# A change to a kernel

A Trainium2 kernel in raw Bass. Each change is traced through the code before it is run; then its result is given, and at the end why.

## The inputs

From the reference program:

~~~python
kernel_name = 'mk_xattn_seq_d1_seqx_r4_64a91f'
~~~

The reference program's inputs, by name, type and shape:

~~~text
x: float32 [16, 112, 320]
ctx_2048: float32 [16, 375, 512]
fside_S_0: float32 [112]
L0_xattn_W_q: float32 [320, 320]
L0_xattn_W_k: float32 [512, 320]
L0_xattn_W_v: float32 [512, 320]
L0_xattn_W_k_ip: float32 [512, 320]
L0_xattn_W_v_ip: float32 [512, 320]
L0_xattn_W_out: float32 [320, 320]
L0_xattn_b_out: float32 [320]
~~~

## The kernel

This version passes the check below. Parts that the changes do not touch are left out, as marked.

~~~python
import concourse.bass as bass
from concourse import mybir
from concourse.alu_op_type import AluOpType as ALU
from contextlib import ExitStack
F32 = mybir.dt.float32
F16 = mybir.dt.float16
ACT = mybir.ActivationFunctionType
AX = mybir.AxisListType
B, S, C = 16, 112, 320
T, E = 375, 512
NIP = 4
TX = T - NIP
H = 20
DH = C // H
P = 128
# ... lines 16 to 22 stand in the diff
HH = H // 2
VW = DH + 1 + NIP
OW = HH * 2 * VW
EPS = 1e-12
SEM_SCALE = 0.5
W_UP = 64.0
G_DOWN = 1.0 / 64.0
Q_SCALE = DH ** -0.5
NM = 10
PIECE_Q, PIECES_K, PIECES_V, PIECES_G = 0, (1, 2, 3), (5, 7, 9), (4, 6, 8)
# ... lines 33 to 37 left out
MAKE_STEP = {0: (0, 0, 2), **{2 * k - 1 + half: (k, half, half + 1) for k in range(1, NM) for half in range(2)}}
TAKE_STEP = {2 * k + 1: k for k in range(NM)}
NX = EC + 1
PIECES_TEXT, PIECE_X = tuple(range(EC)), EC
SPLIT_STEP = {2: 0, 4: 1, 6: 2, 8: 3, 10: 4}
POOL_PIECES = (2, 3, PIECE_X)
DVE_PIECES = tuple(k for k in range(NX) if k not in POOL_PIECES)
# ... lines 45 to 52 stand in the diff
SOFT = len(SOFT_AT)
# ... lines 54 to 61 stand in the diff
    return START_ORDER.index(k) if a.n == 0 else k
def channels(j):
    return P if j < CC - 1 else CR
class Batch:
    def __init__(self, n, odd, pair):
        self.n, self.odd, self.pair = n, odd, pair
    def next(self):
        return Batch(self.n + 1, 1 - self.odd, self.pair + self.odd)
    def last(self):
        return Batch(self.n - 1, 1 - self.odd, self.pair - (1 - self.odd))
def build(nc, x, x_t, ctx_t, ip, ip_t, mask, w_q, w_k, w_v, w_k_ip, w_v_ip, w_out, b_out, out):
    scratch = nc.dram_tensor("v_ip_scratch", (B * NIP, C), F32, kind="Internal").ap()
    stack = ExitStack()
    with stack:
        def sb(name, shape, dt=F32):
            return stack.enter_context(nc.sbuf_tensor(name, shape, dt))
        def ps(name, shape):
            return stack.enter_context(nc.psum_tensor(name, shape, F32))
        def sem(name):
            return stack.enter_context(nc.semaphore(name))
        ident = sb("ident", [P, P])
        ident_16 = sb("ident_16", [P, P], F16)
# ... lines 84 to 117 left out
        k_hi = sb("k_hi", [P, CC, T], F16)
        k_lo = sb("k_lo", [P, CC, T], F16)
        q_hi = sb("q_hi", [P, CC, 2, S_PAD], F16)
        q_lo = sb("q_lo", [P, CC, 2, S_PAD], F16)
        k_st = [sb(f"k_st{i}", [P, NG, T], F16) for i in range(2)]
        q_st = [sb(f"q_st{i}", [P, NG, 2, S_PAD], F16) for i in range(2)]
        gram_hi = [sb(f"gram_hi{i}", [TC, NT, TX], F16) for i in range(2)]
        gram_lo = [sb(f"gram_lo{i}", [TC, NT, TX], F16) for i in range(2)]
        gram_2hi = sb("gram_2hi", [TC, 2, TX], F16)
# ... lines 127 to 135 stand in the diff
        half_sb = [sb(f"half_sb{i}", [S, 2, OW]) for i in range(2)]
        ip_score = [sb(f"ip_score{i}", [S, H, NIP]) for i in range(2)]
        vals = sb("vals", [S, H, VW])
        rsum = sb("rsum", [S, H])
# ... lines 140 to 151 left out
        ps_pT = ps("ps_pT", [P, 512])
        ps_gram = [ps(f"ps_gram{i}", [P, 512]) for i in range(2)]
        ps_val = ps("ps_val", [P, 512])
        ps_prep = [ps(f"ps_prep{i}", [P, 512]) for i in range(2)]
        s_w = [sem(f"s_w{i}") for i in range(4)]
        s_wq, s_wo, s_ip = sem("s_wq"), sem("s_wo"), sem("s_ip")
        s_small = sem("s_small")
        s_ctx, s_x = sem("s_ctx"), [sem(f"s_x{i}") for i in range(2)]
        s_xt = [sem(f"s_xt{i}") for i in range(2)]
        s_ctx0 = [sem(f"s_ctx0_{e}") for e in range(EC)]
        s_vip_out, s_vip_in = sem("s_vip_out"), sem("s_vip_in")
        s_kst = [sem(f"s_kst{i}") for i in range(2)]
        s_qst = [sem(f"s_qst{i}") for i in range(2)]
        s_store = sem("s_store")
        s_zero, s_const, s_qmask, s_wsplit_hi, s_wsplit_lo = (sem(n) for n in ("s_zero", "s_const", "s_qmask", "s_wsplit_hi", "s_wsplit_lo"))
        s_wk_last = sem("s_wk_last")
        s_pool_set, s_fill, s_ipsq, s_ipdiag = sem("s_pool_set"), sem("s_fill"), sem("s_ipsq"), sem("s_ipdiag")
        s_setup_pe, s_setup_ev = sem("s_setup_pe"), sem("s_setup_ev")
        s_prep, s_prep_hi, s_prep_lo, s_part_lo = sem("s_prep"), sem("s_prep_hi"), sem("s_prep_lo"), sem("s_part_lo")
        s_split_hi, s_split_lo, s_split_pool = sem("s_split_hi"), sem("s_split_lo"), sem("s_split_pool")
# ... lines 172 to 179 stand in the diff
        s_fin_exp, s_attn_hi = sem("s_fin_exp"), sem("s_attn_hi")
        s_text_out, s_fin, s_fin_ev = sem("s_text_out"), sem("s_fin"), sem("s_fin_ev")
        SETUP_BANKS = (ps_prep[0], ps_gram[0], ps_gram[1])
        block = stack.enter_context(nc.Block())
        def reached(eng, s, value):
            if not (isinstance(value, int) and value <= 0):
                eng.wait_ge(s, value)
# ... lines 187 to 190 left out
        def load_rows(eng, dst, src, s):
            eng.dma_start(dst[:, 0:CC - 1, 0:C], src[0:(CC - 1) * P, :].rearrange("(c p) n -> p c n", p=P)).then_inc(s, 16)
            eng.dma_start(dst[0:CR, CC - 1, 0:C], src[(CC - 1) * P:C, :]).then_inc(s, 16)
# ... lines 194 to 198 left out
        def q_restack(odd, terms):
            return restack(q_st[odd], (q_hi, q_hi, q_lo, q_lo), terms)
        def k_restack(odd, terms):
            return restack(k_st[odd], (k_hi, k_lo, k_hi, k_lo), terms)
        @block.sync
        def _(sp):
            def load_ctx(a):
                sp.wait_ge(s_split_hi, NX * (a.n - 1) + PIECES_TEXT[-1] + 1)
                sp.wait_ge(s_split_lo, len(DVE_PIECES) * a.n)
                sp.wait_ge(s_split_pool, len(POOL_PIECES) * a.n - 1)
                sp.dma_start(ctx_sb[:, :, :], ctx_t[a.n, :, :].rearrange("(c p) t -> p c t", p=P)).then_inc(s_ctx, 16)
            def load_xt(a):
                reached(sp, s_split_hi, NX * (a.n - 1))
                reached(sp, s_split_pool, len(POOL_PIECES) * (a.n - 1))
                sp.dma_start(xt_sb[a.odd][:, 0:CC - 1, :], x_t[a.n, 0:(CC - 1) * P, :].rearrange("(c p) s -> p c s", p=P)).then_inc(s_xt[a.odd], 16)
                sp.dma_start(xt_sb[a.odd][0:CR, CC - 1, :], x_t[a.n, (CC - 1) * P:C, :]).then_inc(s_xt[a.odd], 16)
# ... lines 215 to 237 stand in the diff
                sp.dma_start(ctx_sb[:, e, :], ctx_t[0, e * P:(e + 1) * P, :]).then_inc(s_ctx0[e], 16)
            sp.wait_ge(s_zero, 1)
            load_xt(Batch(0, 0, 0))
            sp.dma_start(ip_rows[:, :], ip[:, :]).then_inc(s_ip, 16)
            sp.dma_start(ip_T[:, :, :], ip_t.rearrange("(c p) n -> p c n", p=P)).then_inc(s_ip, 16)
            load_context_weight(sp, 2)
            load_context_weight(sp, 1)
            load_xt(Batch(1, 1, 0))
            load_ctx(Batch(1, 1, 0))
            load_context_weight(sp, 3)
            sp.dma_start(bias_sb[:, :], b_out.partition_broadcast(S)).then_inc(s_small, 16)
            sp.dma_start(mask_sb[:, :], mask.rearrange("(s a) -> s a", a=1)).then_inc(s_small, 16)
            sp.wait_ge(s_const, 3)
            stack_q(Batch(0, 0, 0), (0, 1))
# ... lines 252 to 267 stand in the diff
            for x_ in xt_sb:
                nc.gpsimd.memset(x_[:, CC - 1, :], 0.0)
            nc.gpsimd.memset(wq_sb[:, 0:CC - 1, C:CC * P], 0.0)
# ... lines 271 to 273 left out
            nc.gpsimd.memset(ident[:, :], 0.0)
# ... lines 275 to 283 left out
            for t_ in (*text_hi, *text_lo):
                nc.gpsimd.memset(t_[:, :, T:T_PAD], 0.0)
            for t_ in (q_hi, q_lo, pT_hi, pT_lo):
                nc.gpsimd.memset(t_[:, :, :, S:S_PAD], 0.0)
            for t_ in (kip_hi, kip_lo):
                nc.gpsimd.memset(t_[:, CC - 1, :, :], 0.0)
            nc.gpsimd.memset(ident_16[:, :], 0.0).then_inc(s_fill, 1)
            pool.wait_ge(s_fill, 3)
            nc.gpsimd.affine_select(out=ident_16[:, :], in_=ident_16[:, :], compare_op=ALU.not_equal, fill=1.0,
                                    base=0, pattern=[[-1, P]], channel_multiplier=1).then_inc(s_const, 1)
# ... lines 294 to 300 stand in the diff
            nc.gpsimd.memset(vip_diag[:, :, :], 0.0).then_inc(s_pool_set, 1)
            def residual(a):
                pool.wait_ge(s_x[a.odd], 16 * (a.pair + 1))
                reached(pool, s_fin_ev, NF * (a.n - 1))
                nc.gpsimd.tensor_tensor(x_bias[a.odd][:, :], x_sb[a.odd][:, :], bias_sb[:, :], ALU.add).then_inc(s_xbias, 1)
            def batch_k_ip(a):
                reached(pool, s_kst[1 - a.odd], 256 * (a.last().pair + 1))
                for k_, ip in ((k_hi, kip_hi), (k_lo, kip_lo)):
                    last = nc.gpsimd.tensor_copy(k_[:, :, TX:T], ip[:, :, :, bass.ds(a.n, 1)].rearrange("p c n a -> p c (n a)"))
                last.then_inc(s_kip, 1)
# ... lines 311 to 313 left out
            pool.wait_ge(s_pool_set, 1)
            nc.gpsimd.tensor_tensor(ip_norm[:, 2:3], ip_norm[:, 1:2], minus_half[0:B * NIP, 0:1], ALU.pow).then_inc(s_pool_set, 1)
            pool.wait_ge(s_small, 32)
            def split_lo(a, k):
                pool.wait_ge(s_split_hi, NX * a.n + k + 1)
                if k in PIECES_TEXT:
                    hi, lo = (t[a.odd][:, k, 0:T] for t in (text_hi, text_lo))
                    last = nc.gpsimd.tensor_tensor(lo, ctx_sb[:, k, :], hi, ALU.subtract)
# ... lines 322 to 332 stand in the diff
                return nc.gpsimd.tensor_tensor(vals[:, half * HH:(half + 1) * HH, :], o[:, :, 0:VW], o[:, :, VW:2 * VW], ALU.add)
            def inverse_roots(part):
# ... lines 335 to 371 stand in the diff
                        residual(b)
                    if turning and SPLIT_STEP.get(h - 4) in POOL_PIECES:
# ... lines 374 to 380 stand in the diff
            def split3(dst, parts_l, parts_r, chunks, part=None):
                n, total = 0, 3 * chunks
                for c in range(chunks):
                    for a, b_ in ((0, 0), (0, 1), (1, 0)):
                        if part is None or c in part:
                            last = nc.tensor.matmul(dst, parts_l(a, c), parts_r(b_, c), start=(n == 0), stop=(n == total - 1))
# ... lines 387 to 389 left out
            def make(a, k, banks=ps_prep, half0=0, half1=2, at=0):
                bank = banks[place(a, k) % len(banks)]
                text = (text_hi[a.odd], text_lo[a.odd])
                part = range(half0 * EC // 2, half1 * EC // 2)
# ... lines 394 to 400 left out
                if k == PIECE_TURN_G and half0 == 0:
                    pe.wait_ge(s_prep_hi, NM * a.n + place(a, PIECES_G[1]) + 1)
# ... lines 403 to 420 left out
                elif k in PIECES_G:
                    i = PIECES_G.index(k)
                    m, n0 = TROWS[i], i * TC
                    hi, lo = text
# ... lines 425 to 445 left out
            def scores(b, h):
# ... lines 447 to 450 left out
                reached(pe, s_prob, g - 1)
                reached(pe, s_ip_score, g - 1)
                nc.tensor.matmul(ps_score[h % 2][:, 0:T], q_st[b.odd][:, h // 2, h % 2, :], k_st[b.odd][:, h // 2, :],
# ... lines 454 to 499 stand in the diff
                reached(pe, s_fin_ev, NF * f.n + k)
                if k == 0:
                    pe.wait_ge(s_soft, SOFT * (f.n + 1))
                    last = nc.tensor.transpose(bank[0:H * NIP, 0:S], fprob[:, :, :].rearrange("s h n -> s (h n)"), ident[0:S, 0:S])
                elif k == 1:
                    pe.wait_ge(s_vip_in, 16 * H)
                    last = nc.tensor.matmul(bank[0:S, 0:C], fprob_T[:, :], vip_diag[:, f.n, :] if isinstance(f.n, int)
# ... lines 507 to 547 left out
            pe.wait_ge(s_prep_lo, NM)
            pe.wait_ge(s_setup_ev, 4)
            def body(b, prepare, turning, finishing):
                finish_step = FINISH_STEP if prepare else LAST_FINISH_STEP
                for h in range(H):
# ... lines 553 to 558 left out
                    elif prepare:
                        transposes(b.next(), 0)
                    if finishing and h in finish_step:
                        finish(b.last(), finish_step[h], NM * (b.n + 1) + (h // 2 if prepare else 0))
                    products(b, h)
                    if prepare and h in MAKE_STEP:
# ... lines 565 to 570 stand in the diff
        @block.scalar
        def _(act):
            def split_hi(a, k, first=False):
                if k in PIECES_TEXT:
                    if first:
                        act.wait_ge(s_ctx0[k], 16)
                    elif k == 0:
# ... lines 578 to 586 left out
            def make_hi(a, k, banks=ps_prep):
                bank = banks[place(a, k) % len(banks)]
                act.wait_ge(s_prep, NM * a.n + place(a, k) + 1)
# ... lines 590 to 600 left out
                elif k in PIECES_G:
# ... lines 602 to 610 left out
                    last = nc.scalar.activation(val[a.odd][0:m, i, :, DH + 1:VW],
                                                bank[0:m, TX - n0:T - n0].unsqueeze(1).to_broadcast([m, H, NIP]), ACT.Copy, scale=G_DOWN)
                else:
                    i = PIECES_V.index(k)
                    m = TROWS[i]
                    last = nc.scalar.activation(val[a.odd][0:m, i, :, 0:DH], bank[0:m, 0:C].rearrange("p (h d) -> p h d", d=DH),
                                                ACT.Copy, scale=1.0 / W_UP)
                last.then_inc(s_prep_hi, 1)
            def exps(b, h):
# ... lines 620 to 640 stand in the diff
                    reached(act, s_text_out, b.n - 1)
                    reached(act, s_soft, SOFT * (b.n - 2) + SOFT_ARGS)
                nc.scalar.activation(half_sb[b.odd][:, half, :], ps_val[0:S, 0:OW], ACT.Copy).then_inc(s_half, 1)
            def fin_exp(f):
                act.wait_ge(s_soft, SOFT * f.n + SOFT_ARGS)
                reached(act, s_soft, SOFT * f.n)
                nc.scalar.activation(fexp[:, :, :], fused[:, :, :], ACT.Exp).then_inc(s_fin_exp, 1)
            def attn_out(f):
                act.wait_ge(s_fin, NF * f.n + 3)
                nc.scalar.activation(attn_hi[:, :, :].rearrange("p c s -> p (c s)"), ps_prep[1][:, 0:CC * S], ACT.Copy).then_inc(s_attn_hi, 1)
# ... lines 651 to 657 left out
            def split_weight(hi, raw, s, loads):
                act.wait_ge(s, 16 * loads)
                nc.scalar.activation(hi, raw, ACT.Copy, scale=W_UP).then_inc(s_wsplit_hi, 1)
# ... lines 661 to 665 left out
            nc.scalar.activation(wk_last[:, :, 0, :], w_raw[:, :, 0, C - CR:C], ACT.Copy, scale=W_UP).then_inc(s_wk_last, 1)
# ... lines 667 to 672 left out
            act.wait_ge(s_prep_hi, place(start, PIECES_K[-1]) + 1)
            act.wait_ge(s_kip, 1)
            for dst, src in k_restack(0, (0, 2)):
                act.dma_start(dst, src).then_inc(s_kst[0], 16)
            make_hi(start, PIECES_V[0], SETUP_BANKS)
            for k in range(NX):
                split_hi(Batch(1, 1, 0), k)
# ... lines 680 to 696 stand in the diff
                        split_hi(b.next().next(), SPLIT_STEP[h])
                    if finishing and (FINISH_STEP if prepare else LAST_FINISH_STEP).get(h) == 2:
                        attn_out(b.last())
                    if h + 3 < H:
# ... lines 701 to 717 stand in the diff
                act.wait_ge(s_store, 16 * B)
            all_batches(body, tail)
        @block.vector
        def _(dve):
            def low_part(out_, psum, scale, hi):
                return nc.vector.scalar_tensor_tensor(out=out_, in0=psum, scalar=scale, in1=hi, op0=ALU.mult, op1=ALU.subtract)
            def add_part(io, psum, scale):
                return nc.vector.scalar_tensor_tensor(out=io, in0=psum, scalar=scale, in1=io, op0=ALU.mult, op1=ALU.add)
            def split_lo(a, k):
                dve.wait_ge(s_split_hi, NX * a.n + k + 1)
                if k in PIECES_TEXT:
                    hi, lo = (t[a.odd][:, k, 0:T] for t in (text_hi, text_lo))
# ... lines 730 to 733 left out
            def make_lo(a, k, banks=ps_prep):
                bank = banks[place(a, k) % len(banks)]
                dve.wait_ge(s_prep_hi, NM * a.n + place(a, k) + 1)
# ... lines 737 to 751 left out
                elif k in PIECES_G:
# ... lines 753 to 756 left out
                    g, gl, v = gram_hi[a.odd], gram_lo[a.odd], val[a.odd]
                    low_part(gl[0:m, i, n0:n0 + m], bank[0:m, 0:m], G_DOWN, g[0:m, i, n0:n0 + m]).then_inc(s_part_lo, 1)
# ... lines 759 to 767 left out
                else:
                    i = PIECES_V.index(k)
                    m = TROWS[i]
                    last = low_part(val[a.odd][0:m, i, :, VW:VW + DH], bank[0:m, 0:C].rearrange("p (h d) -> p h d", d=DH),
                                    1.0 / W_UP, val[a.odd][0:m, i, :, 0:DH])
                last.then_inc(s_prep_lo, 1)
            def minimum(b, h):
                g = H * b.n + h
# ... lines 776 to 786 stand in the diff
                dve.wait_ge(s_dual, g + 1)
                nc.vector.tensor_tensor_reduce(out=quad_junk[:, h % 2, :], in0=ps_gram[h % 2][0:S, 0:TX], in1=dual[:, h % 2, :], scale=1.0,
                                               scalar=0.0, op0=ALU.mult, op1=ALU.add,
                                               accum_out=quad[b.odd][:, h:h + 1]).then_inc(s_quad, 1)
            def norms(f, k, h0, h1):
                r, n = rsum[:, h0:h1], nrm[:, :, h0:h1]
                if k == 0:
                    return nc.vector.reciprocal(r, vals[:, h0:h1, DH])
                if k == 1:
# ... lines 796 to 809 stand in the diff
                if k:
                    reached(dve, s_soft, SOFT * f.n + k)
                if k < SOFT_NORMS:
                    if k == 0:
# ... lines 814 to 822 stand in the diff
                    last = pair(fused[:, :, :], vals[:, :, DH + 1:VW], over_ip(nrm[:, 0, :]), ALU.mult)
                elif k == 6:
                    inv = ip_inv[:, :, bass.ds(f.n, 1)].rearrange("s n b -> s b n").to_broadcast([S, H, NIP])
                    last = pair(fused[:, :, :], fused[:, :, :], inv, ALU.mult)
                elif k == 7:
                    dve.wait_ge(s_ip_score, H * (f.n + 1))
                    last = pair(fused[:, :, :], fused[:, :, :], ip_score[f.odd][:, :, :], ALU.subtract)
                elif k == 8:
                    last = reduce(fmax[:, 0, :], fused[:, :, :], AX.X, ALU.max)
                elif k == 9:
                    last = pair(fused[:, :, :], fused[:, :, :], over_ip(fmax[:, 0, :]), ALU.subtract)
                elif k == 10:
                    dve.wait_ge(s_fin_exp, f.n + 1)
                    last = reduce(fmax[:, 1, :], fexp[:, :, :], AX.X, ALU.add)
                elif k == 11:
                    last = v.reciprocal(fmax[:, 2, :], fmax[:, 1, :])
                else:
                    reached(dve, s_fin, NF * f.n)
                    last = v.scalar_tensor_tensor(out=fprob[:, :, :], in0=fexp[:, :, :], scalar=mask_sb[:, 0:1], in1=over_ip(fmax[:, 2, :]),
                                                  op0=ALU.mult, op1=ALU.mult)
                last.then_inc(s_soft, 1)
            def finish(f, k):
# ... lines 845 to 848 left out
                elif k == 1:
                    dve.wait_ge(s_text_out, f.n + 1)
                    last = nc.vector.tensor_tensor(attn[:, 0:C], bank[0:S, 0:C], text_out[:, :], ALU.add)
                elif k == 2:
                    dve.wait_ge(s_attn_hi, f.n + 1)
                    hi, lo = (t[:, :, :].rearrange("p c s -> p (c s)") for t in (attn_hi, attn_lo))
# ... lines 855 to 864 left out
            nc.vector.tensor_scalar(q_mask[:, :], q_mask[:, :], -Q_SCALE / W_UP, None, ALU.mult).then_inc(s_qmask, 1)
            for k in range(NX):
                split_lo(start, k)
            def split_weight(n, lo, raw, hi):
                dve.wait_ge(s_wsplit_hi, n + 1)
                low_part(lo, raw, W_UP, hi).then_inc(s_wsplit_lo, 1)
            def copy_q(pieces):
                for dst, src in pieces:
                    nc.vector.tensor_copy(dst, src).then_inc(s_qst[0], 16)
# ... lines 874 to 879 left out
            dve.wait_ge(s_prep_lo, place(start, PIECE_Q) + 1)
# ... lines 881 to 898 left out
            dve.wait_ge(s_prep_lo, place(start, PIECES_K[-1]) + 1)
            dve.wait_ge(s_kip, 1)
            for dst, src in k_restack(0, (3,)):
                nc.vector.tensor_copy(dst, src).then_inc(s_kst[0], 16)
            dve.wait_ge(s_ip, 32)
            nc.vector.tensor_tensor_reduce(out=ip_sq[:, :], in0=ip_rows[:, :], in1=ip_rows[:, :], scale=1.0, scalar=0.0,
                                           op0=ALU.mult, op1=ALU.add, accum_out=ip_norm[:, 0:1]).then_inc(s_chain, 1)
            dve.wait_ge(s_chain, 2)
            nc.vector.tensor_scalar(ip_norm[:, 1:2], ip_norm[:, 0:1], EPS * EPS, None, ALU.max).then_inc(s_ipsq, 1)
            make_lo(start, PIECES_V[0], SETUP_BANKS)
            dve.wait_ge(s_pool_set, 2)
            nc.vector.tensor_scalar(ip_norm[:, 3:4], ip_norm[:, 2:3], SEM_SCALE / G_DOWN, None, ALU.mult).then_inc(s_chain, 1)
            dve.wait_ge(s_chain, 3)
            nc.vector.tensor_scalar(ip_diag[:, :], ident[0:64, 0:64], ip_norm[:, 3:4], None, ALU.mult).then_inc(s_ipdiag, 1)
            for k in range(NX):
                split_lo(Batch(1, 1, 0), k)
            make_lo(start, PIECES_V[1], SETUP_BANKS)
            minimum(start, 0)
            minimum(start, 1)
            dve.wait_ge(s_setup_pe, 2)
            nc.vector.tensor_copy(ip_inv[:, :, :].rearrange("s n b -> s (n b)"), ps_prep[1][0:S, 0:64]).then_inc(s_setup_ev, 1)
# ... lines 920 to 926 stand in the diff
            def body(b, prepare, turning, finishing):
                later = 0 if prepare else SOFT_LATER
                finish_step = FINISH_STEP if prepare else LAST_FINISH_STEP
                def softly(h, place):
                    if finishing and (h - later, place) in SOFT_AT:
                        soft(b.last(), SOFT_AT[h - later, place])
                for h in range(H):
                    if h + 3 < H:
                        minimum(b, h + 3)
                    elif prepare:
# ... lines 937 to 945 stand in the diff
                        finish(b.last(), finish_step[h])
                    softly(h, 1)
                    quadratic(b, h)
# ... lines 949 to 959 stand in the diff
_INS = ['fside_S_0', 'L0_xattn_W_q', 'L0_xattn_W_k', 'L0_xattn_W_v', 'L0_xattn_W_k_ip', 'L0_xattn_W_v_ip',
        'L0_xattn_W_out', 'L0_xattn_b_out']
def kernel(**inputs):
# ... lines 963 to 979 left out
~~~

## The check

Each version is built for the chip and then run in the instruction-level simulator with its race detector on. The run must end, and the outputs must be finite and agree with the reference within bounds. A version can fail by a data race, a semaphore race, a deadlock, NaN or inf, wrong values, a read of memory that it has not written, or a refusal by the build. The simulator fills memory that was never written with NaN and refuses most reads of bytes that still belong to an earlier tile.

## Change 1, to the kernel above

~~~diff
--- before.py
+++ after.py
@@ -16,7 +16,7 @@
 EC = E // P
 CC = (C + P - 1) // P
 CR = C - (CC - 1) * P
-TC = T // 3
+TC = P
 NT = 3
 TROWS = [min(TC, TX - i * TC) for i in range(NT)]
 NG = C // 32
@@ -45,8 +45,11 @@
 NF = 4
 FINISH_STEP = {12: 0, 14: 1, 16: 2, 18: 3}
 LAST_FINISH_STEP = {13: 0, 15: 1, 17: 2, 19: 3}
-VALS_STEP, POW_STEPS, EXP_STEP = 0, (3, 4, 5, 6), 9
-SOFT_AT = {(2, 0): 0, (2, 1): 1, (2, 2): 2, (3, 0): 3,
+HI_SLOTS = LO_SLOTS = 4
+VAL_LATER = 2
+AHEAD_VALS_STEP, AHEAD_NORM_STEPS, AHEAD_POW_STEPS = 13, (14, 15, 16, 17), (18, 19)
+VALS_STEP, POW_STEPS, EXP_STEP = 2, (5, 6), 9
+SOFT_AT = {(3, 1): 0, (3, 2): 1, (4, 0): 2, (4, 1): 3,
            (7, 2): 4, (8, 0): 5, (8, 1): 6, (8, 2): 7, (9, 0): 8, (9, 1): 9,
            (10, 1): 10, (10, 2): 11, (11, 0): 12}
 SOFT_LATER = 1
@@ -54,8 +57,11 @@
 SOFT_NORMS, SOFT_ARGS = 4, 10
 TEXT_OUT_STEP = 8
 K_IP_STEP, RESIDUAL_STEP = 1, 11
-POW_HEADS = H // len(POW_STEPS)
-AHEAD_VALS_STEP, AHEAD_NORM_STEPS, AHEAD_POW_STEPS = 14, (15, 16, 17, 18), (18, 19)
+POWS = len(AHEAD_POW_STEPS) + len(POW_STEPS)
+POW_HEADS = H // POWS
+AHEAD = 1 + SOFT_NORMS
+Q_STACK_STEP, K_STACK_STEP, LOAD_X_STEP = 2, 8, 17
+VIP_AT = {(0, 1): 2, (0, 16): 3, (0, 17): 3, (0, 18): 3, (0, 19): 3, (1, 0): 1, (1, 1): 3, (1, 7): 1, (1, 9): 1}
 S_PAD = P
 T_PAD = NT * P
 def place(a, k):
@@ -127,9 +133,10 @@
         val = [sb(f"val{i}", [TC, NT, H, 2 * VW], F16) for i in range(2)]
         low = sb("low", [S, 4])
         prob = sb("prob", [S, 4, T])
-        pT_hi = sb("pT_hi", [TC, 2, NT, S_PAD], F16)
-        pT_lo = sb("pT_lo", [TC, 2, NT, S_PAD], F16)
-        prob_16 = sb("prob_16", [S, 2, TX], F16)
+        prob_hi = sb("prob_hi", [S, HI_SLOTS, T_PAD], F16)
+        prob_lo = sb("prob_lo", [S, LO_SLOTS, T_PAD], F16)
+        pT_hi = sb("pT_hi", [TC, HI_SLOTS, NT, S_PAD], F16)
+        pT_lo = sb("pT_lo", [TC, LO_SLOTS, NT, S_PAD], F16)
         dual = sb("dual", [S, 2, TX])
         quad_junk = sb("quad_junk", [S, 2, TX])
         quad = [sb(f"quad{i}", [S, H]) for i in range(2)]
@@ -172,8 +179,9 @@
         s_xbias, s_kip = sem("s_xbias"), sem("s_kip")
         s_score, s_low, s_prob = sem("s_score"), sem("s_low"), sem("s_prob")
         s_ip_score = sem("s_ip_score")
-        s_pT, s_pT_hi, s_pT_lo = sem("s_pT"), sem("s_pT_hi"), sem("s_pT_lo")
-        s_prob_16, s_dual = sem("s_prob_16"), sem("s_dual")
+        s_prob_hi, s_prob_lo, s_dual = sem("s_prob_hi"), sem("s_prob_lo"), sem("s_dual")
+        s_pT, s_pT_hi = sem("s_pT"), sem("s_pT_hi")
+        s_pT_lo = [sem(f"s_pT_lo{i}") for i in range(LO_SLOTS)]
         s_gram, s_val, s_quad, s_half = sem("s_gram"), sem("s_val"), sem("s_quad"), sem("s_half")
         s_ahead = sem("s_ahead")
         s_vals, s_chain, s_soft, s_rn = sem("s_vals"), sem("s_chain"), sem("s_soft"), sem("s_rn")
@@ -215,23 +223,32 @@
             def load_x(a):
                 reached(sp, s_xbias, a.n - 1)
                 sp.dma_start(x_sb[a.odd][:, :], x[a.n, :, :]).then_inc(s_x[a.odd], 16)
-            def stack_q(a, terms=range(4)):
-                reached(sp, s_score, H * (a.n - 1))
-                sp.wait_ge(s_prep_lo, NM * a.n + place(a, PIECE_Q) + 1)
-                for dst, src in q_restack(a.odd, terms):
+            def stack_q(a, terms=range(4), part=slice(0, 16)):
+                if part.start == 0:
+                    reached(sp, s_score, H * (a.n - 1))
+                    sp.wait_ge(s_prep_lo, NM * a.n + place(a, PIECE_Q) + 1)
+                for dst, src in q_restack(a.odd, terms)[part]:
                     sp.dma_start(dst, src).then_inc(s_qst[a.odd], 16)
-            def stack_k(a, terms=range(4)):
-                sp.wait_ge(s_prep_lo, NM * a.n + place(a, PIECES_K[-1]) + 1)
-                sp.wait_ge(s_kip, a.n + 1)
-                for dst, src in k_restack(a.odd, terms):
+            def stack_k(a, terms=range(4), part=slice(0, 16)):
+                if part.start == 0:
+                    sp.wait_ge(s_prep_lo, NM * a.n + place(a, PIECES_K[-1]) + 1)
+                    sp.wait_ge(s_kip, a.n + 1)
+                for dst, src in k_restack(a.odd, terms)[part]:
                     sp.dma_start(dst, src).then_inc(s_kst[a.odd], 16)
-            def spread_v_ip():
+            def turn_lo(b, h):
+                g = H * b.n + h
+                sp.wait_ge(s_prob_lo, g + 1)
+                reached(sp, s_val, g + 1 - LO_SLOTS)
+                sp.dma_start_transpose(pT_lo[:, h % LO_SLOTS, :, 0:S], prob_lo[:, h % LO_SLOTS, :]).then_inc(s_pT_lo[h % LO_SLOTS], 16)
+            def bring_v_ip():
                 sp.wait_ge(s_setup_ev, 4)
                 sp.dma_start(scratch[:, :], vip_rows[:, :]).then_inc(s_vip_out, 16)
-                sp.wait_ge(s_vip_out, 16)
-                sp.wait_ge(s_pool_set, 1)
+            def spread_v_ip(h0, h1):
+                if h0 == 0:
+                    sp.wait_ge(s_vip_out, 16)
+                    sp.wait_ge(s_pool_set, 1)
                 vip_view = scratch.rearrange("(n b) c -> n b c", n=NIP)
-                for h in range(H):
+                for h in range(h0, h1):
                     sp.dma_start(vip_diag[h * NIP:(h + 1) * NIP, :, h * DH:(h + 1) * DH],
                                  vip_view[:, :, h * DH:(h + 1) * DH]).then_inc(s_vip_in, 16)
             for e in range(EC):
@@ -252,16 +269,28 @@
             stack_k(Batch(0, 0, 0), (1,))
             load_rows(sp, wo_sb, w_out, s_wo)
             load_x(Batch(0, 0, 0))
+            for h in range(2):
+                turn_lo(Batch(0, 0, 0), h)
             def body(b, prepare, turning, finishing):
-                if turning:
-                    load_ctx(b.next().next())
-                    load_xt(b.next().next())
-                if isinstance(b.n, int) and b.n == 0:
-                    spread_v_ip()
-                if prepare:
-                    stack_q(b.next())
-                    stack_k(b.next())
-                    load_x(b.next())
+                for h in range(H):
+                    if h + 2 < H:
+                        turn_lo(b, h + 2)
+                    elif prepare:
+                        turn_lo(b.next(), h + 2 - H)
+                    if turning and h == 0:
+                        load_ctx(b.next().next())
+                        load_xt(b.next().next())
+                    if (b.n, h) == (0, 0):
+                        bring_v_ip()
+                    if (b.n, h) in VIP_AT:
+                        done = sum(VIP_AT[at] for at in VIP_AT if at < (b.n, h))
+                        spread_v_ip(done, done + VIP_AT[b.n, h])
+                    if prepare and 0 <= h - Q_STACK_STEP < 8:
+                        stack_q(b.next(), part=slice(2 * (h - Q_STACK_STEP), 2 * (h - Q_STACK_STEP) + 2))
+                    if prepare and 0 <= h - K_STACK_STEP < 8:
+                        stack_k(b.next(), part=slice(2 * (h - K_STACK_STEP), 2 * (h - K_STACK_STEP) + 2))
+                    if prepare and h == LOAD_X_STEP:
+                        load_x(b.next())
             all_batches(body, lambda b: None)
         @block.gpsimd
         def _(pool):
@@ -294,7 +323,8 @@
             nc.gpsimd.memset(minus_half[:, :], -0.5)
             nc.gpsimd.memset(ones[:, :], 1.0)
             nc.gpsimd.memset(attn[:, C:CC * P], 0.0)
-            nc.gpsimd.memset(prob[:, :, TX:T], 0.0)
+            nc.gpsimd.memset(prob_hi[:, :, TX:T_PAD], 0.0)
+            nc.gpsimd.memset(prob_lo[:, :, TX:T_PAD], 0.0)
             for v in val:
                 nc.gpsimd.memset(v[:, :, :, DH:DH + 1], 1.0)
                 nc.gpsimd.memset(v[:, :, :, VW + DH:VW + DH + 1], 0.0)
@@ -322,11 +352,12 @@
                 else:
                     last = nc.gpsimd.tensor_tensor(x_lo[:, :, :], xt_sb[a.odd][:, :, :], x_hi[:, :, :], ALU.subtract)
                 last.then_inc(s_split_pool, 1)
-            def duals(b, h):
-                g = H * b.n + h
-                pool.wait_ge(s_prob_16, g + 1)
-                reached(pool, s_quad, g - 1)
-                nc.gpsimd.tensor_tensor(dual[:, h % 2, :], prob[:, h % 4, 0:TX], prob_16[:, h % 2, :], ALU.subtract).then_inc(s_dual, 1)
+            def probs_lo(b, h):
+                g = H * b.n + h
+                pool.wait_ge(s_prob_hi, g + 1)
+                reached(pool, s_pT_lo[h % LO_SLOTS], 16 * (g // LO_SLOTS))
+                nc.gpsimd.tensor_tensor(prob_lo[:, h % LO_SLOTS, 0:TX], prob[:, h % 4, 0:TX], prob_hi[:, h % HI_SLOTS, 0:TX],
+                                        ALU.subtract).then_inc(s_prob_lo, 1)
             def sum_values(f, half):
                 pool.wait_ge(s_half, 2 * f.n + half + 1)
                 o = half_sb[f.odd][:, half, :].rearrange("s (h w) -> s h w", w=2 * VW)
@@ -335,37 +366,36 @@
                 h0 = part * POW_HEADS
                 nc.gpsimd.tensor_tensor(nrm[:, 3, h0:h0 + POW_HEADS], nrm[:, 2, h0:h0 + POW_HEADS],
                                         minus_half[0:S, 0:POW_HEADS], ALU.pow).then_inc(s_rn, 1)
-            def end(f, step, ahead=False):
-                if step == VALS_STEP:
+            def end_ahead(f, step):
+                if step == AHEAD_VALS_STEP:
                     reached(pool, s_text_out, f.n)
                     reached(pool, s_soft, SOFT * (f.n - 1) + SOFT_ARGS)
-                    if not ahead:
-                        sum_values(f, 0)
+                    sum_values(f, 0).then_inc(s_ahead, 1)
+                if step in AHEAD_POW_STEPS:
+                    pool.wait_ge(s_ahead, AHEAD * (f.n + 1))
+                    inverse_roots(AHEAD_POW_STEPS.index(step))
+            def end(f, step):
+                if step == VALS_STEP:
                     sum_values(f, 1).then_inc(s_vals, 1)
-                if step in POW_STEPS and not (ahead and POW_STEPS.index(step) * POW_HEADS < HH):
+                if step in POW_STEPS:
                     pool.wait_ge(s_soft, SOFT * f.n + SOFT_NORMS)
-                    inverse_roots(POW_STEPS.index(step))
+                    inverse_roots(len(AHEAD_POW_STEPS) + POW_STEPS.index(step))
                 if step == TEXT_OUT_STEP:
                     pool.wait_ge(s_vals, f.n + 1)
                     reached(pool, s_fin_ev, NF * f.n)
                     nc.gpsimd.tensor_tensor(text_out[:, :].rearrange("s (h d) -> s h d", d=DH), vals[:, :, 0:DH],
                                             rsum[:, :].unsqueeze(2).to_broadcast([S, H, DH]), ALU.mult).then_inc(s_text_out, 1)
-            duals(Batch(0, 0, 0), 0)
+            for h in range(2):
+                probs_lo(Batch(0, 0, 0), h)
             def body(b, prepare, turning, finishing):
                 for h in range(H):
-                    if h + 1 < H:
-                        duals(b, h + 1)
+                    if h + 2 < H:
+                        probs_lo(b, h + 2)
                     elif prepare:
-                        duals(b.next(), 0)
+                        probs_lo(b.next(), h + 2 - H)
                     if finishing:
                         end(b.last(), h)
-                    if not prepare and h == AHEAD_VALS_STEP:
-                        pool.wait_ge(s_text_out, b.n)
-                        pool.wait_ge(s_soft, SOFT * (b.n - 1) + SOFT_ARGS)
-                        sum_values(b, 0).then_inc(s_ahead, 1)
-                    if not prepare and h in AHEAD_POW_STEPS:
-                        pool.wait_ge(s_ahead, 1 + SOFT_NORMS)
-                        inverse_roots(AHEAD_POW_STEPS.index(h))
+                    end_ahead(b, h)
                     if prepare and h == K_IP_STEP:
                         batch_k_ip(b.next())
                     if h == RESIDUAL_STEP:
@@ -374,7 +404,7 @@
                         split_lo(b.next().next(), SPLIT_STEP[h - 4])
             def tail(b):
                 for step in range(TEXT_OUT_STEP + 1):
-                    end(b.last(), step, ahead=True)
+                    end(b.last(), step)
             all_batches(body, tail)
         @block.tensor
         def _(pe):
@@ -454,46 +484,60 @@
                                  start=True, stop=True).then_inc(s_score, 1)
             def transposes(b, h):
                 g = H * b.n + h
-                pe.wait_ge(s_prob, g + 1)
-                reached(pe, s_pT_lo, g)
+                turned = ps_pT[:, :].bitcast(F16)[:, 512 * (h % 2):512 * (h % 2) + NT * S]
+                pe.wait_ge(s_prob_hi, g + 1)
+                reached(pe, s_pT_hi, g - 1)
                 for i in range(NT):
-                    last = nc.tensor.transpose(ps_pT[0:TC, i * S:(i + 1) * S], prob[:, h % 4, i * TC:(i + 1) * TC],
-                                               ident[0:S, 0:S])
+                    last = nc.tensor.transpose(turned[:, i * S:(i + 1) * S], prob_hi[:, h % HI_SLOTS, i * TC:(i + 1) * TC],
+                                               ident_16[0:S, 0:S])
                 last.then_inc(s_pT, 1)
+            def gram_part(b, h, i):
+                hi, gh, gl = pT_hi[0:TROWS[i], h % HI_SLOTS, i, :], gram_hi[b.odd], gram_lo[b.odd]
+                nc.tensor.matmul(ps_gram[h % 2][:, 0:TX], hi, gh[0:TROWS[i], i, :], start=(i == 0), stop=False, skip_group_check=True)
+                last = nc.tensor.matmul(ps_gram[h % 2][:, i * TC:TX], hi, gl[0:TROWS[i], i, i * TC:TX], start=False,
+                                        stop=(i == NT - 1), skip_group_check=True)
+                if i == NT - 1:
+                    last.then_inc(s_gram, 1)
+            def val_part(b, h, i):
+                r, o, v = TROWS[i], h % HH * 2 * VW, val[b.odd]
+                nc.tensor.matmul(ps_val[:, o:o + 2 * VW], pT_hi[0:r, h % HI_SLOTS, i, :], v[0:r, i, h, :], start=(i == 0), stop=False,
+                                 skip_group_check=True)
+                last = nc.tensor.matmul(ps_val[:, o:o + VW], pT_lo[0:r, h % LO_SLOTS, i, :], v[0:r, i, h, 0:VW], start=False,
+                                        stop=(i == NT - 1), skip_group_check=True)
+                if i == NT - 1:
+                    last.then_inc(s_val, 1)
+            def values_ready(b, h):
+                g = H * b.n + h
+                pe.wait_ge(s_pT_lo[h % LO_SLOTS], 16 * (g // LO_SLOTS + 1))
+                if h % HH == 0:
+                    reached(pe, s_half, 2 * b.n + h // HH)
             def products(b, h):
                 g = H * b.n + h
                 if h == 0:
                     pe.wait_ge(s_prep_lo, NM * (b.n + 1))
-                pe.wait_ge(s_pT_lo, g + 1)
+                pe.wait_ge(s_pT_hi, g + 1)
                 reached(pe, s_quad, g - 1)
-                gh, gl, v = gram_hi[b.odd], gram_lo[b.odd], val[b.odd]
-                hh = h % HH
-                o = hh * 2 * VW
-                def gram_part(i):
-                    hi = pT_hi[0:TROWS[i], h % 2, i, :]
-                    nc.tensor.matmul(ps_gram[h % 2][:, 0:TX], hi, gh[0:TROWS[i], i, :], start=(i == 0), stop=False, skip_group_check=True)
-                    last = nc.tensor.matmul(ps_gram[h % 2][:, i * TC:TX], hi, gl[0:TROWS[i], i, i * TC:TX], start=False,
-                                            stop=(i == NT - 1), skip_group_check=True)
-                    if i == NT - 1:
-                        last.then_inc(s_gram, 1)
-                def val_part(i):
-                    r = TROWS[i]
-                    nc.tensor.matmul(ps_val[:, o:o + 2 * VW], pT_hi[0:r, h % 2, i, :], v[0:r, i, h, :], start=(i == 0), stop=False,
-                                     skip_group_check=True)
-                    last = nc.tensor.matmul(ps_val[:, o:o + VW], pT_lo[0:r, h % 2, i, :], v[0:r, i, h, 0:VW], start=False,
-                                            stop=(i == NT - 1), skip_group_check=True)
-                    if i == NT - 1:
-                        last.then_inc(s_val, 1)
-                if hh == 0:
+                late = (b, h - VAL_LATER) if h >= VAL_LATER else (b.last(), h - VAL_LATER + H)
+                if g < VAL_LATER:
                     for i in range(NT):
-                        gram_part(i)
-                    reached(pe, s_half, 2 * b.n + h // HH)
+                        gram_part(b, h, i)
+                elif late[1] % HH == 0:
                     for i in range(NT):
-                        val_part(i)
+                        gram_part(b, h, i)
+                    values_ready(*late)
+                    for i in range(NT):
+                        val_part(*late, i)
                 else:
+                    gram_part(b, h, 0)
+                    values_ready(*late)
                     for i in range(NT):
-                        gram_part(i)
-                        val_part(i)
+                        val_part(*late, i)
+                        if i + 1 < NT:
+                            gram_part(b, h, i + 1)
+            def late_values(b, h):
+                values_ready(b, h)
+                for i in range(NT):
+                    val_part(b, h, i)
             def finish(f, k, made):
                 bank = ps_prep[(k + 1) % 2]
                 pe.wait_ge(s_prep_lo, made)
@@ -565,6 +609,8 @@
                         k, half0, half1 = MAKE_STEP[h]
                         make(b.next(), k, half0=half0, half1=half1, at=h)
             def tail(b):
+                for h in range(H - VAL_LATER, H):
+                    late_values(b.last(), h)
                 for k in range(NF):
                     finish(b.last(), k, NM * B)
             all_batches(body, tail)
@@ -620,21 +666,25 @@
                 g = H * b.n + h
                 act.wait_ge(s_low, g + 1)
                 reached(act, s_dual, g - 3)
+                reached(act, s_prob_lo, g - 3)
                 nc.scalar.activation(prob[:, h % 4, 0:TX], ps_score[h % 2][0:S, 0:TX], ACT.Exp, bias=low[:, h % 4:h % 4 + 1],
                                      scale=-1.0).then_inc(s_prob, 1)
                 if h == 0:
                     reached(act, s_soft, SOFT * (b.n - 2) + SOFT_ARGS)
                 nc.scalar.activation(ip_score[b.odd][:, h, :], ps_score[h % 2][0:S, TX:T], ACT.Copy).then_inc(s_ip_score, 1)
+            def turned_out(b, h):
+                g = H * b.n + h
+                act.wait_ge(s_pT, g + 1)
+                reached(act, s_val, g + 1 - HI_SLOTS)
+                turned = ps_pT[:, :].bitcast(F16)[:, 512 * (h % 2):512 * (h % 2) + NT * S]
+                nc.scalar.activation(pT_hi[:, h % HI_SLOTS, :, 0:S], turned.rearrange("p (c s) -> p c s", s=S), ACT.Copy).then_inc(s_pT_hi, 1)
             def probs_hi(b, h):
                 g = H * b.n + h
-                act.wait_ge(s_pT, g + 1)
-                reached(act, s_val, g - 1)
-                nc.scalar.activation(pT_hi[:, h % 2, :, 0:S], ps_pT[0:TC, 0:NT * S].rearrange("p (c s) -> p c s", s=S), ACT.Copy).then_inc(s_pT_hi, 1)
-            def halve(b, h):
-                g = H * b.n + h
                 act.wait_ge(s_prob, g + 1)
-                reached(act, s_dual, g - 1)
-                nc.scalar.activation(prob_16[:, h % 2, :], prob[:, h % 4, 0:TX], ACT.Copy, scale=0.5).then_inc(s_prob_16, 1)
+                reached(act, s_pT, g + 1 - HI_SLOTS)
+                reached(act, s_prob_lo, g + 1 - HI_SLOTS)
+                reached(act, s_dual, g + 1 - HI_SLOTS)
+                nc.scalar.activation(prob_hi[:, h % HI_SLOTS, 0:TX], prob[:, h % 4, 0:TX], ACT.Copy).then_inc(s_prob_hi, 1)
             def half_out(b, half):
                 act.wait_ge(s_val, H * b.n + (half + 1) * HH)
                 if half == 0:
@@ -680,17 +730,18 @@
             make_hi(start, PIECES_V[1], SETUP_BANKS)
             exps(start, 0)
             exps(start, 1)
+            probs_hi(start, 0)
             make_hi(start, PIECES_V[2], SETUP_BANKS)
-            probs_hi(start, 0)
-            halve(start, 0)
+            probs_hi(start, 1)
+            turned_out(start, 0)
             exps(start, 2)
             split_weight(wo_hi[:, :, :], wo_sb[:, :, :], s_wo, 2)
             def body(b, prepare, turning, finishing):
                 for h in range(H):
                     if h + 1 < H:
-                        probs_hi(b, h + 1)
+                        turned_out(b, h + 1)
                     elif prepare:
-                        probs_hi(b.next(), 0)
+                        turned_out(b.next(), 0)
                     if prepare and h in TAKE_STEP:
                         make_hi(b.next(), TAKE_STEP[h])
                     if turning and h in SPLIT_STEP:
@@ -701,17 +752,20 @@
                         exps(b, h + 3)
                     elif prepare:
                         exps(b.next(), h + 3 - H)
-                    if h % HH == HH - 1:
-                        half_out(b, h // HH)
-                    if h + 1 < H:
-                        halve(b, h + 1)
+                    if h + 2 < H:
+                        probs_hi(b, h + 2)
                     elif prepare:
-                        halve(b.next(), 0)
+                        probs_hi(b.next(), h + 2 - H)
+                    if h == HH - 1 + VAL_LATER:
+                        half_out(b, 0)
+                    if finishing and h == VAL_LATER - 1:
+                        half_out(b.last(), 1)
                     if finishing and h == EXP_STEP + (0 if prepare else SOFT_LATER):
                         fin_exp(b.last())
                     if finishing and h == H - 1:
                         store(b.last())
             def tail(b):
+                half_out(b.last(), 1)
                 fin_exp(b.last())
                 attn_out(b.last())
                 store(b.last())
@@ -776,11 +830,11 @@
                 dve.wait_ge(s_score, g + 1)
                 reached(dve, s_prob, g - 3)
                 nc.vector.tensor_reduce(low[:, h % 4:h % 4 + 1], ps_score[h % 2][0:S, 0:TX], AX.X, ALU.min).then_inc(s_low, 1)
-            def probs_lo(b, h):
-                g = H * b.n + h
-                dve.wait_ge(s_pT_hi, g + 1)
-                nc.vector.tensor_tensor(pT_lo[:, h % 2, :, 0:S], ps_pT[0:TC, 0:NT * S].rearrange("p (c s) -> p c s", s=S),
-                                        pT_hi[:, h % 2, :, 0:S], ALU.subtract).then_inc(s_pT_lo, 1)
+            def duals(b, h):
+                g = H * b.n + h
+                dve.wait_ge(s_prob_hi, g + 1)
+                nc.vector.scalar_tensor_tensor(out=dual[:, h % 2, :], in0=prob[:, h % 4, 0:TX], scalar=2.0, in1=prob_hi[:, h % HI_SLOTS, 0:TX],
+                                               op0=ALU.mult, op1=ALU.subtract).then_inc(s_dual, 1)
             def quadratic(b, h):
                 g = H * b.n + h
                 dve.wait_ge(s_gram, g + 1)
@@ -796,14 +850,14 @@
                     return nc.vector.tensor_tensor(n[:, 0, :], quad[f.odd][:, h0:h1], r, ALU.mult)
                 if k == 2:
                     return nc.vector.tensor_tensor(n[:, 1, :], n[:, 0, :], r, ALU.mult)
-                return nc.vector.tensor_scalar(n[:, 2, :], n[:, 1, :], 2.0 / G_DOWN, EPS * EPS, ALU.mult, ALU.max)
+                return nc.vector.tensor_scalar(n[:, 2, :], n[:, 1, :], 1.0 / G_DOWN, EPS * EPS, ALU.mult, ALU.max)
             def norms_ahead(f, k):
-                dve.wait_ge(s_ahead, k + 1)
+                dve.wait_ge(s_ahead, AHEAD * f.n + k + 1)
                 if k == 0:
                     dve.wait_ge(s_quad, H * f.n + HH)
                     dve.wait_ge(s_text_out, f.n)
                 norms(f, k, 0, HH).then_inc(s_ahead, 1)
-            def soft(f, k, ahead=False):
+            def soft(f, k):
                 def over_ip(v):
                     return v.unsqueeze(2).to_broadcast([S, H, NIP])
                 v, reduce, pair = nc.vector, nc.vector.tensor_reduce, nc.vector.tensor_tensor
@@ -814,9 +868,9 @@
                         dve.wait_ge(s_vals, f.n + 1)
                         dve.wait_ge(s_quad, H * (f.n + 1))
                         reached(dve, s_text_out, f.n)
-                    last = norms(f, k, HH if ahead else 0, H)
+                    last = norms(f, k, HH, H)
                 elif k == 4:
-                    dve.wait_ge(s_rn, len(POW_STEPS) * (f.n + 1))
+                    dve.wait_ge(s_rn, POWS * (f.n + 1))
                     reached(dve, s_fin_exp, f.n)
                     last = pair(nrm[:, 0, :], nrm[:, 3, :], rsum[:, :], ALU.mult)
                 elif k == 5:
@@ -920,7 +974,7 @@
             dve.wait_ge(s_setup_pe, 3)
             nc.vector.tensor_copy(vip_rows[:, :], ps_val[0:64, 0:C]).then_inc(s_setup_ev, 1)
             make_lo(start, PIECES_V[2], SETUP_BANKS)
-            probs_lo(start, 0)
+            duals(start, 0)
             minimum(start, 2)
             split_weight(3, wo_lo[:, :, :], wo_sb[:, :, :], wo_hi[:, :, :])
             dve.wait_ge(s_small, 32)
@@ -937,9 +991,9 @@
                         minimum(b.next(), h + 3 - H)
                     softly(h, 0)
                     if h + 1 < H:
-                        probs_lo(b, h + 1)
+                        duals(b, h + 1)
                     elif prepare:
-                        probs_lo(b.next(), 0)
+                        duals(b.next(), 0)
                     if prepare and h in TAKE_STEP:
                         make_lo(b.next(), TAKE_STEP[h])
                     if finishing and h in finish_step:
@@ -949,11 +1003,11 @@
                     softly(h, 2)
                     if turning and SPLIT_STEP.get(h) in DVE_PIECES:
                         split_lo(b.next().next(), SPLIT_STEP[h])
-                    if not prepare and h in AHEAD_NORM_STEPS:
+                    if h in AHEAD_NORM_STEPS:
                         norms_ahead(b, AHEAD_NORM_STEPS.index(h))
             def tail(b):
                 for k in range(SOFT):
-                    soft(b.last(), k, ahead=True)
+                    soft(b.last(), k)
                 for k in range(NF):
                     finish(b.last(), k)
             all_batches(body, tail)
~~~

### Trace

1. The hunks, in order.
 - Constants: TC goes 125→128, so TROWS is 128, 128, 115. Also new `HI_SLOTS = LO_SLOTS = 4`, `VAL_LATER = 2`, and moved soft/ahead/pow steps.
 - Buffers: `prob_hi`, `prob_lo` [112,4,384] F16; `pT_hi`, `pT_lo` grow to four slots; `prob_16` goes.
 - Semaphores: `s_prob_hi`, `s_prob_lo`, four `s_pT_lo`.
 - SP: sliced restacks, `turn_lo` DMA transposes, spread of `vip_diag` in portions.
 - Pool: pad memsets, `probs_lo`, `end_ahead`.
 - PE: F16 transposes into two halves of `ps_pT`; value products two heads late.
 - ACT: `turned_out`, `probs_hi`, moved `half_out`.
 - DVE: `duals`; norms scale 2.0→1.0; norms split by half for every batch.

2. Arithmetic. The old dual was p − hi/2 with scale 2/G_DOWN. The new one is 2p − hi with 1/G_DOWN. The quadratic sum is the same, so no value changes. The old half copy and the new full copy differ only by a power of two.

3. Slot indices. H = 20 and 20 % 4 = 0, so h % 4 equals g % 4 across batches.
 - `prob`: `exps` at g = 4 waits `s_dual` ≥ 1 and `s_prob_lo` ≥ 1. The third reader, `probs_hi`, is covered by the same two waits, since `duals` and `probs_lo` wait for its `s_prob_hi`.
 - `prob_hi`: the write at g = 4 waits `s_pT`, `s_prob_lo` and `s_dual` ≥ 1, covering its three readers.
 - `pT_hi`: `turned_out` at g = 4 waits `s_val` ≥ 1, and head 0's gram products precede its value products on PE.

4. The `prob_lo` path. `probs_lo` at g = 4 waits `s_pT_lo[0]` ≥ 16, the transpose of head 0. `turn_lo` at g = 4 waits `s_prob_lo` ≥ 5 and `s_val` ≥ 1. PE waits `16 * (g // LO_SLOTS + 1)`, which is 32 for g = 4. Can two DMAs in flight feed one slot's semaphore? No: `s_val` ≥ g − 3 means the previous transpose of that slot was already awaited in full. All these transposes are issued by SP. The Trainium skill's DMA page warns about two transposing streams; only one is printed. Data is 2-byte, 112 partitions is a multiple of 16, and slot starts are multiples of 256 bytes within the tile.

5. First writes. Pool clears columns 371:384 of all four slots of both `prob_hi` and `prob_lo`, and `t_[:, :, :, S:S_PAD]` clears all four slots of each pT tile. Chunk 2 of a transpose therefore reads zeros beyond column 371, and products take only 115 of its rows. `probs_lo` itself completes before the DMA reads `prob_lo`.

6. Late values. At g = 0 and 1 only gram runs. At h = 2, head 0's values run; at batch 1, h = 0 and 1, heads 18 and 19 of batch 0 run; the PE tail covers 18 and 19 of the last batch. ACT's `half_out(b, 0)` at h = 11 needs ten values, and products(11) supplies head 9. PE at h = 12 then waits `s_half` for head 10. `half_out(b.last(), 1)` at h = 1 needs products(b, 1), whose `turned_out` was issued at ACT h = 0. No cycle closes. Does a make overwrite `val[b.last().odd]` too early? The G and V pieces come at PE steps after h = 1, and ACT waits their `s_prep`.

7. Other waits. At body h, SP waits for val h − 2, which products(h) produces, while `turn_lo(h + 2)` is first consumed at products(h + 4). Q restacking begins at h = 2, after DVE takes Q at h = 1; K begins at h = 8, after K's last piece at h = 7. The `VIP_AT` counts sum to 2 + 12 + 1 + 3 + 1 + 1 = 20, done before `finish` k = 1 in batch 1.

8. Norm split. `s_ahead` receives one from Pool and four from DVE per batch; Pool waits `AHEAD * (f.n + 1)` before its next batch, so values 5n + 1 to 5n + 5 are reached by a fixed sequence. Pow parts 0 and 1 cover heads 0–9; parts 2 and 3 cover 10–19; `s_rn` gains four. `vals` is reused at h = 13, after the text and soft waits. This closes.

9. `if g < VAL_LATER`, `(b.n, h) == (0, 0)` and `(b.n, h) in VIP_AT` need an integer `b.n`. `isinstance` tests elsewhere show it may be a loop value. `all_batches` is left out, so this cannot be settled and remains a risk for the build or for missing values.

10. PSUM `ps_pT`. It is [128, 512] F32, 2 KiB, one bank. `512 * (h % 2)` in F16 elements selects byte 0 or byte 1024: both halves share the bank and all quadrants. Is a PE write of one half ordered against ACT's read of the other? The explicit wait is `reached(pe, s_pT_hi, g - 1)`, which covers only the reader two heads back.

11. Steady state. ACT at body h issues `turned_out(h + 1)`, then `probs_hi(h + 2)`. Transposes of g = h + 2 wait `s_prob_hi` ≥ h + 3, raised by that later ACT instruction. The Trainium skill's PSUM page gives ScalarE a strict FIFO queue, so middle trips follow the intended alternation: for g = 7, `turned_out(6)` precedes `probs_hi(7)`.

12. First trip. The ACT setup differs: `probs_hi(start, 0)`, `make_hi`, `probs_hi(start, 1)`, `turned_out(start, 0)`. Transposes of g = 1 wait `s_prob_hi` ≥ 2, already raised before `turned_out(0)`, and `reached(pe, s_pT_hi, 0)` emits no wait. The first wait that covers `turned_out(0)` is in `products(b, 0)`, `s_pT_hi` ≥ 1. Transposes(1) appear to precede it, since the printed `elif` has next-batch transposes before products. The setup waits `s_prep_lo` ≥ NM and `s_setup_ev` ≥ 4 lead back to work before `probs_hi(1)`, not to `turned_out(0)`. The exact scores call in lines 553–558 is left out; a call for head 3 would wait `s_prob` ≥ 2, also before it.

13. So PE may write bytes 1024 onward while ACT reads bytes 0–671 of the same bank. The PSUM page says disjoint columns do not help: a TensorE write against a ScalarE read of one bank and quadrant raises PSUM_COLLISION. The releasing event is `probs_hi(1)`'s completion, after which ACT immediately begins the read, so overlap is plausible.

14. Ranking: the setup conflict on `ps_pT` is the one concrete unordered bank access, met before the first product. The symbolic tests in step 9 are second and depend on unseen lines. The remaining slot protocols close. The forecast is a PSUM bank conflict, with real doubt because the bytes are disjoint and detection must work by bank.

Verdict before the run: it fails with a data race (chance of passing: 47 in 100).

### Result

The version failed with a data race.

~~~text
PsumBankConflict: PSUM bank conflict (core 0): PE WRITE(ps_pT) and the earlier Activation READ(ps_pT) both use PSUM bank 2, partitions 0-31, and nothing orders them: the earlier instruction is Activation instruction #49 and engine PE is only synchronized with Activation instructions through #48.
Prior Instruction I-13835 : ACT Activation wait:S[s_pT]>=1 out=[dt.float16@pT_hi_set:[[1536, 128], [128, 3], [1, 112]]] in=[dt.float16@ps_pT_set:[[1024, 128], [1, 336]], 0, 1, 0] func=ActivationFunctionType.Copy  update:S[s_pT_hi]++1
Current Instruction I-3407 :  PE Matmult wait:S[s_prob_hi]>=2 out=[dt.float16@ps_pT_set+512:[[1024, 128], [1, 112]]] in=[dt.float16@ident_16_set:[[128, 112], [1, 112]], dt.float16@prob_hi_set+384:[[1536, 112], [1, 128]]] start_tensor_calc=True stop_tensor_calc=True is_transpose=True tile_size=(128, 128) tile_position=(0, 0) 
~~~

## Trying a fix

Step 12 found it: the Matmult with `s_prob_hi`>=2 is the transpose of head 1, Activation #49 is `turned_out(start, 0)`, and #48 is `probs_hi(start, 1)`. Only the second-last reader is awaited. Both halves share bank 2, so `transposes` must await every earlier reader.

~~~diff
--- before.py
+++ after.py
@@ -487,5 +487,5 @@
                 turned = ps_pT[:, :].bitcast(F16)[:, 512 * (h % 2):512 * (h % 2) + NT * S]
                 pe.wait_ge(s_prob_hi, g + 1)
-                reached(pe, s_pT_hi, g - 1)
+                reached(pe, s_pT_hi, g)
                 for i in range(NT):
                     last = nc.tensor.transpose(turned[:, i * S:(i + 1) * S], prob_hi[:, h % HI_SLOTS, i * TC:(i + 1) * TC],
~~~

Head 1's transposes now wait for `s_pT_hi` >= 1, and head g's for `turned_out` of g - 1. That reader needs only the transposes of g - 1, and in the body it already precedes `probs_hi` of g on ACT, so no cycle arises. The opposite direction keeps its `s_pT` wait. The remaining risk is a later fault hidden so far, in the DMA transposes, the slot waits or the symbolic loop tests. Chance of passing: 75 in 100.

The patched version failed with a data race.

~~~text
RaceCondition: Single-core race (core 0)
WRITE(dual) without proper synchronization with prior op READ(dual) which is DVE instruction #68, but this WRITE is only synchronized with DVE instructions through #66.
Prior Instruction I-18875 : DVE TENSOR_TENSOR_REDUCE wait:S[s_dual]>=1 out=[dt.float32@quad_junk_set:[[742, 112], [1, 371]], dt.float32@quad0_set:[[20, 112], [1, 1]]] in=[dt.float32@ps_gram0_set:[[512, 112], [1, 371]], dt.float32@dual_set:[[742, 112], [1, 371]], 0, 1] isa_opcode=174 verify=True op_name=TENSOR_TENSOR_REDUCE rd1_en=True subdim=0 shape=CustomDveShape.TTSS imm2=0.0 row=1 perf_max=0 stateful=False 
[cut]
~~~

### A second try, on top of the first

The bank conflict on `ps_pT` is gone; another fault that it hid now shows. The message, cut after the prior instruction, says that a write of `dual` is synchronized only through DVE #66, while `quadratic` of head 0, #68, reads that tile with `s_dual`>=1. The writer is likely `duals` of head 2, next to use slot 0. The change moved `duals` from Pool, where it had `reached(pool, s_quad, g - 1)`, to DVE and dropped that wait. `dve.wait_ge(s_prob_hi, g + 1)` orders nothing behind #68, and queue order does not satisfy the check. A repair can await the reader two heads back. For head 2, `s_quad` >= 1 is exactly #68's increment. The other printed slots reused by one engine, among them `prob`, `prob_hi`, `quad_junk` and `vals`, have waits that lead back to their last use.

~~~diff
--- before.py
+++ after.py
@@ -834,4 +834,5 @@
                 g = H * b.n + h
                 dve.wait_ge(s_prob_hi, g + 1)
+                reached(dve, s_quad, g - 1)
                 nc.vector.scalar_tensor_tensor(out=dual[:, h % 2, :], in0=prob[:, h % 4, 0:TX], scalar=2.0, in1=prob_hi[:, h % HI_SLOTS, 0:TX],
                                                op0=ALU.mult, op1=ALU.subtract).then_inc(s_dual, 1)
~~~

Before `duals` of g, DVE now awaits `quadratic` of g - 2, issued one step earlier in the same queue, also across a batch boundary. The wait therefore cannot deadlock, and for g of 0 and 1 none is emitted. The rest of the pipeline, above all the sliced stacking and the norms run ahead in every batch, has not yet been reached by the check, so a further hidden fault remains possible. Chance of passing: 77 in 100.

The patched version passed the check.

The run confirms both waits together; the `s_quad` wait was not run without the first. The patched version was not run on a chip. The patch orders both reported pairs. For `dual`, both instructions stand in one in-order queue, so the runs do not show that the `s_quad` wait does more than satisfy the check. It gives up only the first trip's overlap of head 1's transposes with `turned_out(start, 0)`. Moving `turned_out` before `probs_hi(start, 1)` might also serve. The first forecast's "needs only the transposes" is false: `turned_out` also awaits `s_val`.

## Why change 1 failed

Two engines may not use one PSUM bank and quadrant at once, disjoint columns included; the Trainium skill's PSUM page gives this rule. Before the change, `reached(pe, s_pT_lo, g)` waited for the previous head's subtraction, which itself waited for `s_pT_hi`. By that page an overlap on a chip raises `PSUM_COLLISION` and can corrupt data; neither version was run on one.

The second fault falls under the check's rule for a reused slot: a compute write needs a wait that leads back to the slot's last reader, and even when both instructions stand in one engine's queue it needs such a wait or an explicit drain between them. Before the change Pool wrote `dual` and awaited that reader through `s_quad`. The run shows that the check reports a DVE write behind a DVE read without such a wait. It does not show that a chip would go wrong there.

The trace in hindsight. Steps 10, 12 and 13 decided the first fault, and the message confirms their pair. Step 11 correctly confines the gap to the first trip.

Step 14 claims more than the trace checked in "The remaining slot protocols close": step 3 examines `prob`, `prob_hi` and `pT_hi`, but not the `dual` slots, although the change drops `reached(pool, s_quad, g - 1)` when `duals` moves to DVE. The run of the first try refuted that claim for `dual`. The patched version has the wait in the DVE `duals` and passes.

Step 9 rested on left-out `all_batches`; the patched version was built, ran to its end and gave correct values, which settles that doubt. Step 12 left the head 3 scores call open, and it proved immaterial.

To carry over. When two of TensorE, ScalarE and VectorE use one PSUM bank in the same quadrant, check that each access is ordered against the other engine's accesses there, whatever the columns, and walk the setup order separately from the loop order. When it moves an instruction to another engine, carry over the wait for the slot's last reader, or find another wait that leads back to it; if that reader now shares the queue, such a wait or an explicit drain between the two is still needed.
